# A change to a kernel

A Trainium2 kernel in raw Bass. Each change is traced through the code before it is run; then its result is given, and at the end why.

## The inputs

From the reference program:

~~~python
kernel_name = 'mk_gnn_resnorm_d2_gnn_r8_ab39b9'
~~~

The reference program's inputs, by name, type and shape:

~~~text
x: float32 [1024, 512]
src: int32 [16384]
dst: int32 [16384]
edge_weight: float32 [16384]
L0_gnn_W_gcn: float32 [2, 512, 512]
L0_gnn_b_gcn: float32 [2, 512]
L0_gnn_W_mlp: float32 [2, 512, 512]
L0_gnn_b_mlp: float32 [2, 512]
L1_gnn_W1: float32 [512, 512]
L1_gnn_b1: float32 [512]
L1_gnn_W2: float32 [512, 512]
L1_gnn_b2: float32 [512]
~~~

## The kernel

This version passes the check below. Parts that the changes do not touch are left out, as marked.

~~~python
from contextlib import ExitStack
import concourse.bass as bass
from concourse import mybir
F32 = mybir.dt.float32
F32R = mybir.dt.float32r
BF16 = mybir.dt.bfloat16
I32 = mybir.dt.int32
ALU = mybir.AluOpType
ACT = mybir.ActivationFunctionType
AX = mybir.AxisListType
P = 128
BANK = 512
SLOPE = 0.01
EPS = 1e-5
WINDOW = 12
REGION = 52
PITCH = 64
SLACK = 16
G = 16
R = 2
def gnn_resnorm(nc, x, src, dst, weight, wg, bg, wm, bm, w1, b1, w2, b2, out):
    N, D = x.shape
    E = src.shape[0]
    NB = N // P
    KD = D // P
    CH = E // P
    HALF = NB // 2
    COLS = NB * WINDOW
    NR = -(-(N - WINDOW + 1) // REGION)
    PER = E // N
    assert D == BANK and CH == P and N == 2 * BANK and NB == 8 and KD == 4 and CH * PER == N * PER * CH // N
    STEP = N // CH
    closing = [min(CH - 1, -(-(REGION * (r + 1) + SLACK) // STEP) - 1) for r in range(NR)]
# ... lines 34 to 36 left out
    AHEAD = 5
    LATE_END = NR - 1 - AHEAD
    BOUNDARIES = [(1, 4), (5, 8), (9, 12), (13, 14), (15, 16), (17, 19)]
# ... lines 40 to 45 left out
    NBATCH = len(BATCHES)
    batch_of = {b: n for n, (b, _) in enumerate(BATCHES)}
    with ExitStack() as ctx:
        start = (nc.sbuf_base + 31) // 32 * 32
        KB = 1024
        ADJ, ATH, B1, B2, WA, WB, SM = (start + k * KB for k in (0, 64, 96, 128, 160, 176, 192))
        SIZES = {F32: 4, F32R: 4, I32: 4, BF16: 2}
        cursor = {}
        def at(name, region, shape, dtype):
            size = SIZES[dtype]
            for n in shape[1:]:
                size *= n
            offset = cursor.get(region, region)
            cursor[region] = offset + (size + 31) // 32 * 32
            return nc.alloc_sbuf_tensor_at(name, shape, dtype, offset=offset)
        def again(region, skip=0):
            cursor[region] = region + skip
# ... lines 63 to 67 left out
        wgt_high = at("wgt_high", ATH, [P, KD, D], F32R)
        wgt_low = at("wgt_low", ATH, [P, KD, D], F32R)
        wm_high = at("wm_high", ATH, [P, KD, D], F32R)
        wm_raw = at("wm_raw", ATH, [P, KD, D], F32)
        cursor[ATH] -= 4 * KD * D
        wm_low = at("wm_low", ATH, [P, KD, D], F32R)
# ... lines 74 to 131 left out
        wm_next = at("wm_next", WB, [P, KD, D], F32)
# ... lines 133 to 135 left out
        ident = at("ident", SM, [P, P], F32)
# ... lines 137 to 147 left out
        LATE = cursor[SM]
# ... lines 149 to 153 left out
        HW = cursor[SM]
# ... lines 155 to 173 left out
        def columns(n):
            used[0] += n
            assert used[0] <= 200
            return small[:, used[0] - n:used[0]]
        deg, dinv, dis, power = columns(8), columns(8), columns(8), columns(8)
# ... lines 179 to 181 left out
        pidx, base_low, base_high, base = columns(1), columns(1), columns(1), columns(1)
        over_high, over_low, spill, off, off_sum = columns(1), columns(1), columns(1), columns(1), columns(1)
        ones_col = columns(1)
        bounds, jumps, jumped = columns(NR - 1), columns(NR - 1), columns(NR - 1)
        max_row = small[0:1, 199:200]
        psum = ctx.enter_context(nc.psum_tensor("psum", [P, 8, BANK], F32))
        flat = psum.rearrange("p b n -> p (b n)")
        FILL, WIDE = (5, 6, 7), (4, 5, 6, 7)
        ring = []
        fillers = {3: [("wgt0", 0, 1)], 7: [("wgt0", 1, 1), ("wgt0", 2, 1)],
                   15: [("wgt0", 3, 1)], 27: [("wc0", 0, 0), ("wc0", 0, 1)], 31: [("wc0", 1, 0), ("wc0", 1, 1)],
                   34: [("wc0", 2, 0)], 40: [("wc0", 2, 1), ("wc0", 3, 0)], 47: [("wc0", 3, 1), ("bias0", 0, 1)], 53: [("biasb0", 0, 1), ("wgt1", 0, 1)],
                   60: [("wgt1", 1, 1), ("wgt1", 2, 1)], 66: [("wgt1", 3, 1)], 73: [("bias1", 0, 1)],
                   79: [("biasb1", 0, 1), ("wc1", 0, 0)], 86: [("wc1", 0, 1)], 92: [("wc1", 1, 0)],
                   99: [("wc1", 1, 1)], 105: [("wc1", 2, 0)], 112: [("wc1", 2, 1)],
                   CH - 1: [("wc1", 3, 0), ("wc1", 3, 1)]}
        stops = sorted(set(closing) | set(fillers))
        filling = [(name, i) for c in sorted(fillers) for name, i, part in fillers[c] if part]
        loads = [0, 16, 28, 35, 41, 48, 61, 74, 80, 87, 93, 100, 106, 113]
        assert all(c - 1 in fillers for c in loads[1:])
        loads = dict(zip(loads, loads[1:] + [CH]))
        ring += [("prep", 0, 5), ("prep", 1, 6), ("prep", 2, 7), ("prep", 3, 4), ("prep", 4, 4), ("deg", 0, 4)]
        n_fill = [0]
        def in_ring(name, i, banks):
            ring.append((name, i, banks[n_fill[0] % len(banks)]))
            n_fill[0] += 1
        for name, i in filling:
            in_ring(name, i, FILL)
        for j in range(NB):
            in_ring("at", j, FILL)
        n_fill[0] = 0
# ... lines 213 to 222 left out
        def bank(name, i=0):
            return psum[:, place[(name, i)], :]
        def buffer_of(n):
            return max(0, n - 2) % 3
        def first_of(n):
            return BATCHES[n][0] if n < 3 else 0
        def copies(r):
            return sum(4 if q % 2 else 2 for q in range(r + 1))
        def ends_at(kind, b0, b1):
            if b0 > LATE_END:
                return late_ends[:, kind, :, b0 - LATE_END - 1:b1 - LATE_END, :]
            return bass.AP(tensor=(cnt if kind else adj), offset=REGION * (b0 + AHEAD) + WINDOW,
                           ap=[[NB * N, P], [N, NB], [REGION, b1 + 1 - b0], [1, WINDOW]])
        sem = lambda name: ctx.enter_context(nc.semaphore(name))
        dst_in, src_in, w_in = sem("dst_in"), sem("src_in"), sem("w_in")
        x_in, x_again_in = sem("x_in"), sem("x_again_in")
        wg_in, wm_in = sem("wg_in"), sem("wm_in")
        bg_in, bm_in, b1_in, b2_in = sem("bg_in"), sem("bm_in"), sem("b1_in"), sem("b2_in")
        w1_in, w2_in = sem("w1_in"), sem("w2_in")
        consts = sem("consts")
        prep = sem("prep")
        ident_ready = sem("ident_ready")
        edge_ready = sem("edge_ready")
        prep_done = sem("prep_done")
        low_high_ready, column_ready, weights_ready = sem("low_high_ready"), sem("column_ready"), sem("weights_ready")
        off_ready, spill_ready, flag_ready = sem("off_ready"), sem("spill_ready"), sem("flag_ready")
# ... lines 249 to 275 left out
        def deg_bank_free(eng):
            eng.wait_ge(deg_ready, 1)
        block = ctx.enter_context(nc.Block())
        @block.sync
        def _(sp):
            rows, by_k = "(c e) -> c e", "(k p) n -> p k n"
            sp.dma_start(dst_i[:], dst.rearrange(rows, e=P)).then_inc(dst_in, 16)
            sp.dma_start(src_i[:], src.rearrange(rows, e=P)).then_inc(src_in, 16)
            sp.dma_start(w_e[:], weight.rearrange(rows, e=P)).then_inc(w_in, 16)
            sp.dma_start(wg_raw[:], wg[0].rearrange(by_k, p=P)).then_inc(wg_in, 16)
            sp.dma_start(wm_raw[:], wm[0].rearrange(by_k, p=P)).then_inc(wm_in, 16)
            with nc.allow_non_contiguous_dma(reason="bias columns"):
                sp.dma_start(bg_raw[:], bg[0].rearrange("(k p) -> p k", p=P)).then_inc(bg_in, 16)
                sp.dma_start(b1_t, b1.rearrange("(k p) -> p k", p=P)).then_inc(b1_in, 16)
            sp.dma_start(bias_rows[2:3, :], bm[0:1, :]).then_inc(bm_in, 16)
            sp.wait_ge(done["wgt0"], KD)
            sp.dma_start(wg_raw[:], wg[1].rearrange(by_k, p=P)).then_inc(wg_in, 16)
            sp.dma_start(wm_next[:], wm[1].rearrange(by_k, p=P)).then_inc(wm_in, 16)
            sp.wait_ge(bg_split, 1)
            with nc.allow_non_contiguous_dma(reason="bias columns"):
                sp.dma_start(bg_raw[:], bg[1].rearrange("(k p) -> p k", p=P)).then_inc(bg_in, 16)
            sp.wait_ge(done["biasb0"], 1)
            sp.dma_start(bias_rows[2:3, :], bm[1:2, :]).then_inc(bm_in, 16)
            sp.wait_ge(done["biasb1"], 1)
            sp.dma_start(x_raw[:], x.rearrange(by_k, p=P)).then_inc(x_in, 16)
            sp.wait_ge(done["h1"], 2 * KD)
            sp.dma_start(xs[:], x.rearrange(by_k, p=P)).then_inc(x_again_in, 16)
            sp.wait_ge(done["h2"], NB)
            sp.dma_start(w1_raw[:], w1.rearrange(by_k, p=P)).then_inc(w1_in, 16)
            sp.dma_start(w2_raw[:], w2.rearrange(by_k, p=P)).then_inc(w2_in, 16)
            sp.wait_ge(taken["h2"], NB)
            sp.dma_start(bias_bc[:], b2.rearrange("(a n) -> a n", a=1).broadcast_to([P, D])).then_inc(b2_in, 16)
            for b in range(NB):
                sp.wait_ge(out_ready, b + 1)
                sp.dma_start(out[b * P:(b + 1) * P, :], xs[:, b, :]).then_inc(stored, 16)
            sp.wait_ge(stored, 16 * NB)
        @block.gpsimd
        def _(pool):
            loose = dict(allow_small_or_imprecise_dtypes=True)
            pool.iota(ramp[:], [[1, P]], base=0, channel_multiplier=0, **loose).then_inc(consts, 1)
            pool.iota(pidx, [[0, 1]], base=0, channel_multiplier=1, **loose).then_inc(consts, 1)
            pool.iota(base_low, [[0, 1]], base=-SLACK, channel_multiplier=STEP, **loose).then_inc(consts, 1)
            pool.iota(base_high, [[0, 1]], base=SLACK, channel_multiplier=STEP, **loose).then_inc(consts, 1)
            pool.iota(bounds, [[REGION, NR - 1]], base=REGION, channel_multiplier=0, **loose).then_inc(consts, 1)
            pool.memset(jumps[:, 0::2], float(2 * BANK - REGION)).then_inc(consts, 1)
            pool.memset(jumps[:, 1::2], float(-2 * BANK - REGION)).then_inc(consts, 1)
            pool.iota(ramp4[:], [[0, 4], [1, P]], base=0, channel_multiplier=0, **loose).then_inc(consts, 1)
            pool.memset(none[:], 0.0).then_inc(consts, 1)
            pool.memset(power, -0.5).then_inc(consts, 1)
            pool.memset(ones3[:], 1.0).then_inc(consts, 1)
            pool.memset(ones_col, 1.0).then_inc(consts, 1)
            def split_bg(l):
                pool.wait_ge(bg_in, 16 * (l + 1))
                if l == 1:
                    pool.wait_ge(done["bias0"], 1)
                pool.tensor_copy(bg_parts[:, :, 0], bg_raw[:]).then_inc(bg_high, 1)
                pool.wait_ge(bg_high, l + 1)
                pool.tensor_tensor(bg_parts[:, :, 1], bg_raw[:], bg_parts[:, :, 0].bitcast(F32),
                                   ALU.subtract).then_inc(bg_split, 1)
            def to_power(safe, res, count):
                pool.tensor_tensor(res, safe, power[:, 0:count], ALU.pow).then_inc(pow_ready, 1)
# ... lines 337 to 340 left out
            def add_loops(counts, read):
                diag = bass.AP(tensor=counts, offset=0, ap=[[NB * N, P], [N + P, NB], [1, P]])
                pool.tensor_tensor(diag, diag.bitcast(F32), ident[:].unsqueeze(1).broadcast_to([P, NB, P]),
                                   ALU.add).then_inc(diag_added, 1)
                pool.wait_ge(diag_added, 1)
                pool.tensor_tensor(cnt_sums[:], read[:, 0, :], read[:, 1, :], ALU.add).then_inc(sums_added, 1)
                for h in range(2, NB):
                    pool.wait_ge(sums_added, h - 1)
                    pool.tensor_tensor(cnt_sums[:], cnt_sums[:], read[:, h, :], ALU.add).then_inc(sums_added, 1)
# ... lines 350 to 359 left out
            def to_rstd(b, count):
                pool.wait_ge(var_ready, count)
                r = rstd[:, 2 * (b % 2):2 * (b % 2) + 2]
                pool.tensor_tensor(r[:, 1:2], r[:, 0:1], power[:, 0:1], ALU.pow).then_inc(rstd_ready, 1)
# ... lines 364 to 372 left out
        def _(act):
            def copy(dest, source, **kw):
                return act.activation(dest, source, ACT.Copy, **kw)
            act.wait_ge(prep_done, 1)
            copy(tables[:, 0:2].rearrange("p a c r -> p (a c) r"),
                 bank("prep", 0)[:, 0:2 * P].unsqueeze(2).broadcast_to([P, 2 * P, R]))\
                .then_inc(low_high_ready, 1)
            act.wait_ge(prep_done, 4)
            copy(tables[:, 2], bank("prep", 3)[:, 0:P].unsqueeze(2).broadcast_to([P, P, R])).then_inc(column_ready, 1)
            def split_wm(l):
                act.wait_ge(wm_in, 16 * (l + 1))
                if l == 1:
                    act.wait_ge(done["bias0"], 1)
                for k in range(KD):
                    copy(wm_high[:, k, :], (wm_next if l else wm_raw)[:, k, :]).then_inc(wm_high_ready, 1)
            def evacuate(r):
                d0 = REGION * r
                slot = psum[:, 2 * (r % 2):2 * (r % 2) + 2, :].rearrange("p k (h d) -> p k h d", d=PITCH)
                act.wait_ge(region_done, r + 1)
                if r % 2 == 0:
                    d1 = min(d0 + PITCH, N)
                else:
                    d1 = min(d0 + REGION, N)
                for n, (b0, b1) in enumerate(BOUNDARIES):
                    if b0 + AHEAD == r:
                        act.wait_ge(head_added, 2 * (n + 1))
                lead = WINDOW if r % 2 else 0
                copy(adj[:, :, d0 + lead:d1], slot[:, 0, :, lead:d1 - d0]).then_inc(evacuated, 1)
                copy(cnt[:, :, d0 + lead:d1], slot[:, 1, :, lead:d1 - d0]).then_inc(evacuated, 1)
                if r % 2:
                    last = min(r + 1, NR - 1)
                    for kind in range(2):
                        ends = bass.AP(tensor=psum, offset=(2 * (r % 2) + kind) * BANK,
                                       ap=[[8 * BANK, P], [PITCH, NB], [REGION, last + 1 - r], [1, WINDOW]])
                        copy(ends_at(kind, r, last), ends).then_inc(evacuated, 1)
            def upper_fill(name, i):
                act.wait_ge(done[name], i + 1)
                if name.startswith("biasb"):
                    if name == "biasb0":
                        copy(bias_t, bank(name)[:, 0:KD]).then_inc(taken[name], 1)
                    else:
                        copy(bias_bc[:], bank(name)).then_inc(taken[name], 1)
                elif name.startswith("bias"):
                    if name == "bias1":
                        act.wait_ge(done["biasb0"], 1)
                    copy(bias_rows[0:2, :], bank(name)[0:2, :]).then_inc(taken[name], 1)
                else:
                    dest = {"wgt0": wgt_high, "wgt1": wgt_high, "wc0": wca_high, "wc1": wcb_high}[name]
                    copy(dest[:, i, :], bank(name, i)).then_inc(high_made[name], 1)
            split_wm(0)
            for c in stops:
                if c in closing:
                    evacuate(closing.index(c))
                for name, i, part in fillers.get(c, []):
                    if part:
                        upper_fill(name, i)
                if c == 47:
                    split_wm(1)
            def upper_at(name, h, j):
                act.wait_ge(done[name], j + 1)
                if name == "at" and j == 0:
                    act.wait_ge(done["wc1"], KD)
                copy(at_high[:, h * HALF:(h + 1) * HALF, j * P:(j + 1) * P],
                     bank(name, j).rearrange("p (b n) -> p b n", b=HALF)).then_inc(high_made[name], 1)
            def upper_x(j):
                if j == 0:
                    act.wait_ge(x_in, 16)
                    act.wait_ge(dinv_ready, 1)
                copy(x_high[:, j, :], x_raw[:, j, :], scale=dinv[:, j:j + 1]).then_inc(x_high_made, 1)
# ... lines 442 to 454 left out
            def bias_row(n):
                act.wait_ge(taken["h1"], n + 1)
                act.activation(tmp[:, n % 3, :], tmp[:, n % 3, :], ACT.Identity,
                               bias=bias_t[:, n % KD:n % KD + 1]).then_inc(h1_biased, 1)
            def upper_row(n):
                h, f = divmod(n, KD)
                act.wait_ge(leaked, n + 1)
                copy(h1_high[:, f, h * BANK:(h + 1) * BANK], tmp[:, n % 3, :]).then_inc(row_high, 1)
# ... lines 463 to 498 left out
        def _(pe):
            order = {(name, i): n for n, (name, i, _) in enumerate(ring)}
            def claim(name, i=0):
                b = place[(name, i)]
                for other, k, c in reversed(ring[:order[(name, i)]]):
                    if c == b:
                        if other == "prep":
                            if k in (0, 3):
                                pe.wait_ge(low_high_ready if k == 0 else column_ready, 1)
                            elif k == 1:
                                pe.wait_ge(weights_ready, 3)
                            else:
                                pe.wait_ge(off_ready if k == 2 else flag_ready, 1)
                        elif other == "deg":
                            deg_bank_free(pe)
                        else:
                            pe.wait_ge(freed[other], k + 1)
                        break
                return psum[:, b, :]
            def turn(dest, blocks):
                for n, b in enumerate(blocks):
                    ins = pe.transpose(dest[:, n * P:(n + 1) * P], b, ident[:])
                return ins
            def split_product(dest, stationary, moving, first=True, end=True, ready=None):
                pairs = []
                for k, ((sh, sl), (mh, ml)) in enumerate(zip(stationary, moving)):
                    pairs += [(k, sh, mh)]
                    pairs += [(k, sl, mh)] if sl is not None else []
                    pairs += [(k, sh, ml)] if ml is not None else []
                seen = -1
                for n, (k, s, m) in enumerate(pairs):
                    if ready is not None and k != seen:
                        ready(k)
                        seen = k
                    ins = pe.matmul(dest, s, m, start=first and n == 0, stop=end and n == len(pairs) - 1,
                                    skip_group_check=True)
                return ins
            pe.wait_ge(ident_ready, 1)
            pe.wait_ge(edge_ready, 2)
            turn(bank("prep", 0), [lo_f[:], hi_f[:]]).then_inc(prep_done, 1)
            pe.wait_ge(w_in, 16)
            turn(bank("prep", 1), [w_e[:]]).then_inc(prep_done, 1)
            pe.wait_ge(edge_ready, 3)
            pe.transpose(bank("prep", 2)[0:1, 0:P], off, ident[:]).then_inc(prep_done, 1)
            pe.wait_ge(edge_ready, 4)
            turn(bank("prep", 3), [col_f[:]]).then_inc(prep_done, 1)
            most = max(n - c for c, n in loads.items())
            regs = [pe.alloc_register(f"off{j}") for j in range(2 * most)]
            offsets = {}
            def load_offsets(c0):
                turns = list(loads).index(c0) % 2
                own = regs[turns * most:turns * most + loads[c0] - c0]
                pe.load(own, off_row[0:1, c0:loads[c0]])
                for j, r in enumerate(own):
                    offsets[c0 + j] = pe.snap(r, min_val=0, max_val=2 * BANK + REGION - 1)
            def window(c, kind):
                return flat[:, bass.ds(offsets[c] + kind * BANK, BANK)]\
                    .rearrange("p (h d) -> p h d", d=PITCH)[:, :, 0:WINDOW]
# ... lines 557 to 569 left out
            def where(c):
                n = max(k for k, (b, _) in enumerate(BATCHES) if b <= c)
                return buffer_of(n), c - BATCHES[n][0] + first_of(n)
            def chunk(c):
                buf, own = where(c)
                stationary = sel[buf][:, own, :]
                for k in range(4):
                    moving = hot[buf][:, k, own, :].rearrange("p (h d) -> p h d", d=WINDOW)
                    ins = pe.matmul(window(c, 1 if k == 0 else 0), stationary, moving,
                                    start=False, stop=False, skip_group_check=True)
                return ins
            def degree(c):
                buf, own = where(c)
                return pe.matmul(bank("deg")[:, 0:3 * NB].rearrange("p (a h) -> p a h", a=3), sel[buf][:, own, :],
                                 hw[:, :, c, :],
                                 start=(c == 0), stop=(c == CH - 1), skip_group_check=True)
            def filler(name, i, part):
                b = bank(name, i) if name.startswith("wc") and part else claim(name, i)
                if name.startswith("wgt"):
                    l = int(name[-1])
                    if i == 0:
                        pe.wait_ge(wg_in, 16 * (l + 1))
                    ins = turn(b, [wg_raw[:, m, i * P:(i + 1) * P] for m in range(KD)])
                elif name.startswith("wc"):
                    l = int(name[-1])
                    s = slice(i * P, (i + 1) * P)
                    if i == 0 and part == 0:
                        pe.wait_ge(wm_low_ready, KD * (l + 1))
                        pe.wait_ge(low_made[f"wgt{l}"], KD)
                    ks = range(part * KD // 2, (part + 1) * KD // 2)
                    ins = split_product(b, [(wgt_high[:, k, s], wgt_low[:, k, s]) for k in ks],
                                        [(wm_high[:, k, :], wm_low[:, k, :]) for k in ks],
                                        first=(part == 0), end=(part == 1))
                elif name.startswith("biasb"):
                    l = int(name[-1])
                    pe.wait_ge(bm_in, 16 * (l + 1))
                    pe.wait_ge(taken[f"bias{l}"], 1)
                    if l == 0:
                        for f in range(KD):
                            ins = pe.matmul(b[:, f:f + 1], bias_rows[:, f * P:(f + 1) * P], ones3[:, 0:1],
                                            start=True, stop=True)
                    else:
                        ins = pe.matmul(b, ones3[:], bias_rows[:], start=True, stop=True)
                else:
                    l = int(name[-1])
                    pe.wait_ge(bg_split, l + 1)
                    pe.wait_ge(wm_low_ready, KD * (l + 1))
                    for k in range(KD):
                        for n, m in enumerate((wm_high, wm_low)):
                            ins = pe.matmul(b[0:2, :], bg_parts[:, k, :], m[:, k, :], start=(k == 0 and n == 0),
                                            stop=(k == KD - 1 and n == 1))
                if part:
                    ins.then_inc(done[name], 1)
            pe.wait_ge(consts, 12)
            pe.wait_ge(off_ready, 1)
            pe.wait_ge(column_ready, 1)
            load_offsets(0)
            LATE_HW = 35
            for c in range(CH):
                if c in batch_of:
                    pe.wait_ge(made, 5 * (batch_of[c] + 1))
# ... lines 631 to 634 left out
                if c in closing:
                    ins.then_inc(region_done, 1)
                if c >= LATE_HW:
                    ins = degree(c)
                    if c + 1 in batch_of:
                        ins.then_inc(batch_used, 1)
                    if c == CH - 1:
                        ins.then_inc(loop_done, 1)
                if c == LATE_HW - 1:
                    pe.wait_ge(flag_ready, 1)
                    pe.wait_ge(hw_made, 1)
                    for k in range(LATE_HW):
                        ins = degree(k)
                        if k + 1 in batch_of:
                            ins.then_inc(batch_used, 1)
                for name, i, part in fillers.get(c, []):
                    filler(name, i, part)
                if c + 1 in loads:
                    load_offsets(c + 1)
                if c == 27:
                    pe.wait_ge(spill_ready, 1)
                    b = claim("prep", 4)
                    pe.transpose(b[0:1, P:2 * P], base, ident[:])
                    pe.transpose(b[0:1, 0:P], spill, ident[:]).then_inc(prep_done, 1)
                if c == closing[5]:
                    uncovered = pe.value_load(flags[0:1, 0:1], min_val=0, max_val=1)
            with pe.If(uncovered > 0):
                pe.wait_ge(gen_ready, 1)
                for n, b in enumerate((dst_f, gen_src, w_e)):
                    ins = pe.transpose(psum[:, 0, n * P:(n + 1) * P], b[:], ident[:])
                ins.then_inc(gen_turned, 1)
                with pe.Fori(0, 2 * NB) as t:
                    with pe.Fori(0, CH) as c:
                        pe.wait_ge(gen_ready, t * CH + c + 2)
                        for kind in range(2):
                            ins = pe.matmul(psum[:, kind, :], gen_sel[:], gen_hot[:, kind, :], start=True, stop=True)
# ... lines 671 to 674 left out
            def turn_adjacency(name, h, j):
                if name == "at":
                    last = min(NR - 1, (P * (j + 1) - 1) // REGION)
                    pe.wait_ge(head_added, 2 * (1 + min(n for n, (_, b1) in enumerate(BOUNDARIES) if b1 >= last)))
                turn(claim(name, j), [adj[:, hb, j * P:(j + 1) * P] for hb in range(h * HALF, (h + 1) * HALF)])\
                    .then_inc(done[name], 1)
            def at_parts(h, j):
                s, c = slice(h * HALF, (h + 1) * HALF), slice(j * P, (j + 1) * P)
                return at_high[:, s, c], at_low[:, s, c]
            def spread(name, h, scales):
                b = claim(name, h)
                for n in range(HALF):
                    hb = h * HALF + n
                    ins = pe.matmul(b[:, n * P:(n + 1) * P], scales[:, hb:hb + 1].broadcast_to([P, P]), ident[:],
                                    start=True, stop=True)
                ins.then_inc(done[name], 1)
# ... lines 691 to 710 left out
            for f in range(KD):
                s = slice(f * P, (f + 1) * P)
                split_product(claim("g1_b", f), [(x_high[:, j, s], x_low[:, j, s]) for j in range(NB)],
                              [at_parts(1, j) for j in range(NB)],
                              ready=(lambda j: pe.wait_ge(low_made["at_b"], j + 1)) if f == 0 else None)\
                    .then_inc(done["g1_b"], 1)
            pe.wait_ge(sums_added, NB - 1)
# ... lines 718 to 721 left out
            def feature_rows(name, wh, wl, gh, gl, ready):
                for n in range(2 * KD):
                    h, f = divmod(n, KD)
                    s, c = slice(f * P, (f + 1) * P), slice(h * BANK, (h + 1) * BANK)
                    split_product(claim(name, n), [(wh[:, k, s], wl[:, k, s]) for k in range(KD)],
                                  [(gh[:, k, c], gl[:, k, c]) for k in range(KD)],
                                  ready=ready(h) if f == 0 else None).then_inc(done[name], 1)
            def node_rows(name, hh, hl, wh, wl, rows):
                for i in range(NB):
                    s = slice(i * P, (i + 1) * P)
                    split_product(claim(name, i), [(hh[:, k, s], hl[:, k, s]) for k in range(KD)],
                                  [(wh[:, k, :], wl[:, k, :]) for k in range(KD)],
                                  ready=(lambda k: pe.wait_ge(row_low, rows + KD * (i // HALF) + k + 1))
                                  if i % HALF == 0 else None).then_inc(done[name], 1)
            pe.wait_ge(low_made["wc0"], KD)
            feature_rows("h1", wca_high, wca_low, g1_high, g1_low,
                         lambda h: lambda k: pe.wait_ge(low_made["g1_b" if h else "g1_a"], k + 1))
            pe.wait_ge(low_made["wc1"], KD)
            node_rows("y1", h1_high, h1_low, wcb_high, wcb_low, 0)
            pe.wait_ge(pow_ready, 2)
            for h in range(2):
                spread("disb", h, dis)
            for i in range(NB):
                s = slice(i * P, (i + 1) * P)
                split_product(claim("h2", i), [(at_high[:, i, j * P:(j + 1) * P], at_low[:, i, j * P:(j + 1) * P])
                                               for j in range(NB)],
                              [(y1_high[:, j, :], y1_low[:, j, :]) for j in range(NB)],
                              ready=(lambda j: pe.wait_ge(low_made["y1"], j + 1)) if i == 0 else None)\
                    .then_inc(done["h2"], 1)
            def gather_rows(exact):
# ... lines 752 to 765 left out
            def sum_rows(exact):
                for i in range(NB):
                    s = slice(i * P, (i + 1) * P)
                    if exact:
                        ops = [(cnt[:, j, s], None) for j in range(NB)], \
                              [(y3_high[:, j, :], y3_low[:, j, :]) for j in range(NB)]
                    else:
                        ops = [(cnt_all[:, j, s], None) for j in range(NB)], \
                              [(y3_high[:, j, :].bitcast(F32), y3_low[:, j, :].bitcast(F32)) for j in range(NB)]
                    split_product(claim("h4", i), *ops,
                                  ready=(lambda j: pe.wait_ge(low_made["y3"], j + 1)) if i == 0 else None)\
                        .then_inc(done["h4"], 1)
# ... lines 778 to 791 left out
        def _(dve):
            steps = {"prep": 0, "norm": 0}
            def then(ins):
                steps["prep"] += 1
                ins.then_inc(prep, 1)
                return steps["prep"]
            def after(count):
                dve.wait_ge(prep, count)
# ... lines 800 to 821 left out
            after(b)
            dve.tensor_tensor(off, off_sum, base, ALU.add).then_inc(edge_ready, 1)
            after(a)
            dve.wait_ge(edge_ready, 2)
            dve.scalar_tensor_tensor(out=col_f[:], in0=hi_f[:], scalar=float(WINDOW), in1=rel_f[:],
                                     op0=ALU.mult, op1=ALU.add).then_inc(edge_ready, 1)
            dve.wait_ge(prep_done, 2)
            wt = bank("prep", 1)[:, 0:P]
            twice = lambda t: t.unsqueeze(2).broadcast_to([P, P, R])
            a = then(dve.tensor_copy(tables[:, 3], twice(wt)))
            after(a)
            a = then(dve.tensor_tensor(w_rest[:], wt, tables[:, 3, :, 0], ALU.subtract))
            dve.wait_ge(prep_done, 3)
            dve.tensor_copy(off_row[:], bank("prep", 2)[0:1, 0:P]).then_inc(off_ready, 1)
            after(a)
            a = then(dve.tensor_copy(tables[:, 4], twice(w_rest[:])))
            after(a)
            dve.tensor_tensor(tables[:, 5], twice(w_rest[:]), tables[:, 4], ALU.subtract).then_inc(weights_ready, 3)
            def make(n, k):
                b, count = BATCHES[n]
                buf, own = buffer_of(n), first_of(n)
                pairs = lambda t: t.rearrange("p c (w r) -> p c w r", r=R)
                column = lambda t, width: tables[:, t, b:b + count, :].unsqueeze(2)\
                    .broadcast_to([P, count, width // R, R])
                counting = lambda width: pairs(ramp4[:, 0:1, 0:width].broadcast_to([P, count, width]))
                sums = lambda kind: pairs(hot[buf][:, kind, own:own + count, :])
                if k == 0:
                    if n >= 5:
                        dve.wait_ge(batch_used, n - 2)
                    ins = dve.tensor_tensor(pairs(sel[buf][:, own:own + count, :]), counting(P), column(0, P),
                                            ALU.is_equal)
                elif k == 1:
                    ins = dve.tensor_tensor(sums(0), counting(COLS), column(2, COLS), ALU.is_equal)
                else:
                    dve.wait_ge(made, 5 * n + 2)
                    ins = dve.tensor_tensor(sums(k - 1), sums(0), column(k + 1, COLS), ALU.mult)
                ins.then_inc(made, 1)
            def make_hw():
                pairs = lambda t: t.rearrange("p c (w r) -> p c w r", r=R)
                column = lambda t: tables[:, t].unsqueeze(2).broadcast_to([P, CH, NB // R, R])
                term = lambda n: pairs(hw[:, n])
                a = then(dve.tensor_tensor(term(2), pairs(ramp4[:, 0:1, 0:NB].broadcast_to([P, CH, NB])), column(1),
                                           ALU.is_equal))
                after(a)
                then(dve.tensor_tensor(term(0), term(2), column(3), ALU.mult))
                b = then(dve.tensor_tensor(term(1), term(2), column(4), ALU.mult))
                after(b)
                dve.tensor_tensor(term(2), term(2), column(5), ALU.mult).then_inc(hw_made, 1)
            def check_windows():
                a = then(dve.tensor_reduce(over_high, rel_f[:], AX.X, ALU.max))
                b = then(dve.tensor_reduce(over_low, rel_f[:], AX.X, ALU.min))
                after(a)
                a = then(dve.tensor_scalar(over_high, over_high, float(1 - WINDOW), None, ALU.add))
                after(a)
                dve.scalar_tensor_tensor(out=spill, in0=over_low, scalar=-1.0, in1=over_high,
                                         op0=ALU.mult, op1=ALU.max).then_inc(spill_ready, 1)
            def take_flag():
                dve.wait_ge(prep_done, 5)
                b = then(dve.tensor_copy(base_row[:], bank("prep", 4)[0:1, P:2 * P]))
                a = then(dve.tensor_copy(step_row[:, P - 1:P], bank("prep", 4)[0:1, 0:1]))
                after(b)
                b = then(dve.tensor_tensor(step_row[:, 0:P - 1], base_row[:, 1:P], base_row[:, 0:P - 1], ALU.subtract))
                after(a)
                after(b)
                a = then(dve.tensor_scalar(step_row[:, 0:P - 1], step_row[:, 0:P - 1], float(-WINDOW), None, ALU.add))
                after(a)
                a = then(dve.tensor_tensor(step_row[:], step_row[:], bank("prep", 4)[0:1, 0:P], ALU.max))
                after(a)
                a = then(dve.tensor_reduce(max_row, step_row[:], AX.X, ALU.max))
                after(a)
                dve.tensor_scalar(flags[0:1, 0:1], max_row, 0.0, None, ALU.is_gt).then_inc(flag_ready, 1)
            dve.wait_ge(consts, 8)
            dve.wait_ge(low_high_ready, 1)
# ... lines 895 to 899 left out
            def add_ends(n):
                b0, b1 = BOUNDARIES[n]
                dve.wait_ge(evacuated, copies(b1))
                for kind, sums in enumerate((adj, cnt)):
                    into = bass.AP(tensor=sums, offset=REGION * b0,
                                   ap=[[NB * N, P], [N, NB], [REGION, b1 + 1 - b0], [1, WINDOW]])
                    ends = ends_at(kind, b0, b1)
                    if kind:
                        dve.tensor_tensor(into, into.bitcast(F32), ends.bitcast(F32), ALU.add).then_inc(head_added, 1)
                    else:
                        dve.tensor_tensor(into, into, ends, ALU.add).then_inc(head_added, 1)
            def lower(name, i, dest, tile, high, scale=1.0):
                dve.wait_ge(high_made[name], i + 1)
                dve.scalar_tensor_tensor(out=dest, in0=tile, scalar=scale, in1=high.bitcast(F32),
                                         op0=ALU.mult, op1=ALU.subtract).then_inc(low_made[name], 1)
            def lower_fill(name, i):
                parts = {"wgt0": (wgt_high, wgt_low), "wgt1": (wgt_high, wgt_low), "wc0": (wca_high, wca_low),
                         "wc1": (wcb_high, wcb_low)}
                if name in parts:
                    high, low = parts[name]
                    lower(name, i, low[:, i, :], bank(name, i), high[:, i, :])
            def lower_wm(l):
                for k in range(KD):
                    dve.wait_ge(wm_high_ready, KD * l + k + 1)
                    dve.tensor_tensor(wm_low[:, k, :], (wm_next if l else wm_raw)[:, k, :],
                                      wm_high[:, k, :].bitcast(F32), ALU.subtract).then_inc(wm_low_ready, 1)
            def make_all(n):
                for k in range(5):
                    make(n, k)
            make_all(1)
            make_all(2)
            for i in range(3):
                lower_fill("wgt0", i)
            make_all(3)
            lower_wm(0)
            lower_fill("wgt0", 3)
            check_windows()
            make_all(4)
            lower_fill("wc0", 0)
            dve.wait_ge(spill_ready, 1)
            make_hw()
            take_flag()
            lower_fill("wc0", 1)
            make_all(5)
            lower_fill("wc0", 2)
            add_ends(0)
            lower_fill("wc0", 3)
            make_all(6)
            lower_fill("wgt1", 0)
            lower_wm(1)
            add_ends(1)
            make(7, 0)
            lower_fill("wgt1", 1)
            lower_fill("wgt1", 2)
            for k in range(1, 5):
                make(7, k)
            lower_fill("wgt1", 3)
            make_all(8)
            add_ends(2)
            lower_fill("wc1", 0)
            make_all(9)
            lower_fill("wc1", 1)
            uncovered = dve.value_load(flags[0:1, 0:1], min_val=0, max_val=1)
            add_ends(3)
            add_ends(4)
            lower_fill("wc1", 2)
            def step(ins):
                steps["norm"] += 1
                ins.then_inc(norm, 1)
                dve.wait_ge(norm, steps["norm"])
            dve.wait_ge(loop_done, 1)
            step(dve.tensor_reduce(deg, bank("deg")[:, 0:3 * NB].rearrange("p (a h) -> p h a", a=3), AX.X, ALU.add))
            step(dve.tensor_scalar(deg_pos, deg, 0.0, None, ALU.is_gt))
            dve.tensor_scalar(deg_safe, deg, 1.2e-38, None, ALU.max).then_inc(deg_ready, 1)
            add_ends(5)
            with dve.If(uncovered > 0):
# ... lines 976 to 1014 left out
            def lower_at(name, h, j):
                s, c = slice(h * HALF, (h + 1) * HALF), slice(j * P, (j + 1) * P)
                lower(name, j, at_low[:, s, c], bank(name, j).rearrange("p (b n) -> p b n", b=HALF), at_high[:, s, c])
            def lower_x(j):
                dve.wait_ge(x_high_made, j + 1)
                dve.scalar_tensor_tensor(out=x_low[:, j, :], in0=x_raw[:, j, :], scalar=dinv[:, j:j + 1],
                                         in1=x_high[:, j, :].bitcast(F32), op0=ALU.mult, op1=ALU.subtract)\
                    .then_inc(x_low_made, 1)
# ... lines 1023 to 1044 left out
            def scale_row(name, n):
                r = rows[0]
                rows[0] += 1
                h = n // KD
                dve.wait_ge(done[name], n + 1)
                if r >= 3:
                    dve.wait_ge(row_low, r - 2)
                dve.tensor_tensor(tmp[:, r % 3, :], bank(name, n), col_scale[:, h * BANK:(h + 1) * BANK],
                                  ALU.mult).then_inc(taken[name], 1)
            def lower_row(dest, high, n):
                r = rows[1]
                rows[1] += 1
                h, f = divmod(n, KD)
                c = slice(h * BANK, (h + 1) * BANK)
                dve.wait_ge(row_high, r + 1)
                dve.tensor_tensor(dest[:, f, c], tmp[:, r % 3, :], high[:, f, c].bitcast(F32),
                                  ALU.subtract).then_inc(row_low, 1)
            dve.wait_ge(taken["dinvb"], 2)
            def leak_row(n):
                row = tmp[:, n % 3, :]
                dve.wait_ge(h1_biased, n + 1)
                dve.scalar_tensor_tensor(out=row, in0=row, scalar=SLOPE, in1=row, op0=ALU.mult,
                                         op1=ALU.max).then_inc(leaked, 1)
# ... lines 1068 to 1079 left out
            def moments(b, z):
                st, mv = stats[:, 6 * (b % 2):6 * (b % 2) + 6], mean_var[:, 2 * (b % 2):2 * (b % 2) + 2]
                step(dve.bn_stats(st, z))
                step(dve.bn_aggr(mv, st))
                dve.tensor_scalar(rstd[:, 2 * (b % 2):2 * (b % 2) + 1], mv[:, 1:2], EPS, None, ALU.add)\
                    .then_inc(var_ready, 1)
            def normalize(b, z, count):
                dve.wait_ge(rstd_ready, count)
                return dve.tensor_scalar(xs[:, b, :], z, mean_var[:, 2 * (b % 2):2 * (b % 2) + 1],
                                         rstd[:, 2 * (b % 2) + 1:2 * (b % 2) + 2], ALU.subtract, ALU.mult)
            def shift_of(b):
                dve.wait_ge(rstd_ready, b + 1)
                if b >= 2:
                    dve.wait_ge(x1_ready, b - 1)
                dve.scalar_tensor_tensor(out=shift[:, b % 2:b % 2 + 1], in0=mean_var[:, 2 * (b % 2):2 * (b % 2) + 1],
                                         scalar=-1.0, in1=rstd[:, 2 * (b % 2) + 1:2 * (b % 2) + 2],
                                         op0=ALU.mult, op1=ALU.mult).then_inc(shift_ready, 1)
            def z_of(b):
                return tmp[:, b % 3, :]
            def lower_x1(b):
                dve.wait_ge(x1_high_made, b + 1)
                dve.scalar_tensor_tensor(out=x1_low[:, b, :], in0=xs[:, b, :], scalar=dis[:, b:b + 1],
                                         in1=x1_high[:, b, :].bitcast(F32), op0=ALU.mult, op1=ALU.subtract)\
                    .then_inc(x1_low_made, 1)
# ... lines 1104 to 1123 left out
            def lower_w(high_sem, low_sem, raw, high, low):
                for k in range(KD):
                    dve.wait_ge(high_sem, k + 1)
                    dve.tensor_tensor(low[:, k, :], raw[:, k, :], high[:, k, :].bitcast(F32),
                                      ALU.subtract).then_inc(low_sem, 1)
# ... lines 1129 to 1151 left out
INPUTS = ["x", "src", "dst", "edge_weight", "L0_gnn_W_gcn", "L0_gnn_b_gcn", "L0_gnn_W_mlp", "L0_gnn_b_mlp",
          "L1_gnn_W1", "L1_gnn_b1", "L1_gnn_W2", "L1_gnn_b2"]
def kernel(**inputs):
# ... lines 1155 to 1159 left out
    for name in INPUTS:
        a = np.ascontiguousarray(inputs[name])
        arrays[f"in_{name}"] = a
        args.append(nc.dram_tensor(f"in_{name}", a.shape, mybir.dt.from_np(a.dtype), kind="ExternalInput").ap())
    out = nc.dram_tensor("out", inputs["x"].shape, F32, kind="ExternalOutput").ap()
# ... lines 1165 to 1168 left out
~~~

## The check

Each version is built for the chip and then run in the instruction-level simulator with its race detector on. The run must end, and the outputs must be finite and agree with the reference within bounds. A version can fail by a data race, a semaphore race, a deadlock, NaN or inf, wrong values, a read of memory that it has not written, or a refusal by the build. The simulator fills memory that was never written with NaN and refuses most reads of bytes that still belong to an earlier tile. The race detector takes semaphore waits and drains, with what follows from them, as order. Queue order serves between TensorE's matmuls and transposes, except in the row-tile case below; on another engine it does not order a compute instruction's write after an earlier compute instruction's read, whatever the distance. It also counts as data races, when nothing orders them, two engines on one PSUM bank and 32-partition quadrant, reads included; two matmuls from different row tiles of one tiling mode into one bank and quadrant; and two Pool instructions in which different Q7 cores both read or both write the same 16 partitions, the cores being counted from each operand's start partition. A wait on an engine's compute instruction covers its earlier compute instructions. Most reads of SBUF or PSUM bytes last written under another tensor's name are refused, padding included.

## Change 1, to the kernel above

~~~diff
--- before.py
+++ after.py
@@ -188,19 +188,19 @@
         flat = psum.rearrange("p b n -> p (b n)")
         FILL, WIDE = (5, 6, 7), (4, 5, 6, 7)
         ring = []
-        fillers = {3: [("wgt0", 0, 1)], 7: [("wgt0", 1, 1), ("wgt0", 2, 1)],
-                   15: [("wgt0", 3, 1)], 27: [("wc0", 0, 0), ("wc0", 0, 1)], 31: [("wc0", 1, 0), ("wc0", 1, 1)],
-                   34: [("wc0", 2, 0)], 40: [("wc0", 2, 1), ("wc0", 3, 0)], 47: [("wc0", 3, 1), ("bias0", 0, 1)], 53: [("biasb0", 0, 1), ("wgt1", 0, 1)],
-                   60: [("wgt1", 1, 1), ("wgt1", 2, 1)], 66: [("wgt1", 3, 1)], 73: [("bias1", 0, 1)],
-                   79: [("biasb1", 0, 1), ("wc1", 0, 0)], 86: [("wc1", 0, 1)], 92: [("wc1", 1, 0)],
-                   99: [("wc1", 1, 1)], 105: [("wc1", 2, 0)], 112: [("wc1", 2, 1)],
-                   CH - 1: [("wc1", 3, 0), ("wc1", 3, 1)]}
+        fillers = {3: [("wgt0", 0, 0, KD)], 7: [("wgt0", 1, 0, KD), ("wgt0", 2, 0, KD)], 15: [("wgt0", 3, 0, KD)],
+                   27: [("wc0", 0, 0, KD)], 31: [("wc0", 1, 0, KD), ("prep", 4, 0, KD)], 34: [("wc0", 2, 0, 2)],
+                   40: [("wc0", 2, 2, KD), ("wc0", 3, 0, 2)], 47: [("wc0", 3, 2, KD), ("bias0", 0, 0, KD)],
+                   53: [("biasb0", 0, 0, KD), ("wgt1", 0, 0, KD), ("wgt1", 1, 0, KD)],
+                   60: [("wgt1", 2, 0, KD), ("wgt1", 3, 0, KD)], 66: [("bias1", 0, 0, KD)],
+                   73: [("biasb1", 0, 0, KD), ("wc1", 0, 0, 2)], 79: [("wc1", 0, 2, KD)], 86: [("wc1", 1, 0, 2)],
+                   92: [("wc1", 1, 2, KD)], 99: [("wc1", 2, 0, 2)], 105: [("wc1", 2, 2, 3)], 112: [("wc1", 2, 3, KD)],
+                   CH - 1: [("wc1", 3, 0, KD)]}
         stops = sorted(set(closing) | set(fillers))
-        filling = [(name, i) for c in sorted(fillers) for name, i, part in fillers[c] if part]
-        loads = [0, 16, 28, 35, 41, 48, 61, 74, 80, 87, 93, 100, 106, 113]
-        assert all(c - 1 in fillers for c in loads[1:])
+        filling = [(name, i) for c in sorted(fillers) for name, i, k0, k1 in fillers[c] if k1 == KD]
+        loads = [0, 16, 28, 35, 41, 48, 54, 61, 67, 74, 80, 87, 93, 100, 106, 113, 121]
         loads = dict(zip(loads, loads[1:] + [CH]))
-        ring += [("prep", 0, 5), ("prep", 1, 6), ("prep", 2, 7), ("prep", 3, 4), ("prep", 4, 4), ("deg", 0, 4)]
+        ring += [("prep", 0, 5), ("prep", 1, 6), ("prep", 2, 7), ("prep", 3, 4), ("deg", 0, 4)]
         n_fill = [0]
         def in_ring(name, i, banks):
             ring.append((name, i, banks[n_fill[0] % len(banks)]))
@@ -419,12 +419,13 @@
                 else:
                     dest = {"wgt0": wgt_high, "wgt1": wgt_high, "wc0": wca_high, "wc1": wcb_high}[name]
                     copy(dest[:, i, :], bank(name, i)).then_inc(high_made[name], 1)
-            split_wm(0)
             for c in stops:
                 if c in closing:
                     evacuate(closing.index(c))
-                for name, i, part in fillers.get(c, []):
-                    if part:
+                if c == closing[1]:
+                    split_wm(0)
+                for name, i, k0, k1 in fillers.get(c, []):
+                    if k1 == KD and name != "prep":
                         upper_fill(name, i)
                 if c == 47:
                     split_wm(1)
@@ -583,8 +584,13 @@
                 return pe.matmul(bank("deg")[:, 0:3 * NB].rearrange("p (a h) -> p a h", a=3), sel[buf][:, own, :],
                                  hw[:, :, c, :],
                                  start=(c == 0), stop=(c == CH - 1), skip_group_check=True)
-            def filler(name, i, part):
-                b = bank(name, i) if name.startswith("wc") and part else claim(name, i)
+            def filler(name, i, k0, k1):
+                b = claim(name, i) if k0 == 0 else bank(name, i)
+                if name == "prep":
+                    pe.wait_ge(spill_ready, 1)
+                    pe.transpose(b[0:1, P:2 * P], base, ident[:])
+                    pe.transpose(b[0:1, 0:P], spill, ident[:]).then_inc(prep_done, 1)
+                    return
                 if name.startswith("wgt"):
                     l = int(name[-1])
                     if i == 0:
@@ -593,13 +599,12 @@
                 elif name.startswith("wc"):
                     l = int(name[-1])
                     s = slice(i * P, (i + 1) * P)
-                    if i == 0 and part == 0:
+                    if i == 0 and k0 == 0:
                         pe.wait_ge(wm_low_ready, KD * (l + 1))
                         pe.wait_ge(low_made[f"wgt{l}"], KD)
-                    ks = range(part * KD // 2, (part + 1) * KD // 2)
-                    ins = split_product(b, [(wgt_high[:, k, s], wgt_low[:, k, s]) for k in ks],
-                                        [(wm_high[:, k, :], wm_low[:, k, :]) for k in ks],
-                                        first=(part == 0), end=(part == 1))
+                    ins = split_product(b, [(wgt_high[:, k, s], wgt_low[:, k, s]) for k in range(k0, k1)],
+                                        [(wm_high[:, k, :], wm_low[:, k, :]) for k in range(k0, k1)],
+                                        first=(k0 == 0), end=(k1 == KD))
                 elif name.startswith("biasb"):
                     l = int(name[-1])
                     pe.wait_ge(bm_in, 16 * (l + 1))
@@ -618,7 +623,7 @@
                         for n, m in enumerate((wm_high, wm_low)):
                             ins = pe.matmul(b[0:2, :], bg_parts[:, k, :], m[:, k, :], start=(k == 0 and n == 0),
                                             stop=(k == KD - 1 and n == 1))
-                if part:
+                if k1 == KD:
                     ins.then_inc(done[name], 1)
             pe.wait_ge(consts, 12)
             pe.wait_ge(off_ready, 1)
@@ -641,22 +646,17 @@
                     if c == CH - 1:
                         ins.then_inc(loop_done, 1)
                 if c == LATE_HW - 1:
-                    pe.wait_ge(flag_ready, 1)
                     pe.wait_ge(hw_made, 1)
                     for k in range(LATE_HW):
                         ins = degree(k)
                         if k + 1 in batch_of:
                             ins.then_inc(batch_used, 1)
-                for name, i, part in fillers.get(c, []):
-                    filler(name, i, part)
+                for name, i, k0, k1 in fillers.get(c, []):
+                    filler(name, i, k0, k1)
                 if c + 1 in loads:
                     load_offsets(c + 1)
-                if c == 27:
-                    pe.wait_ge(spill_ready, 1)
-                    b = claim("prep", 4)
-                    pe.transpose(b[0:1, P:2 * P], base, ident[:])
-                    pe.transpose(b[0:1, 0:P], spill, ident[:]).then_inc(prep_done, 1)
-                if c == closing[5]:
+                if c == closing[8]:
+                    pe.wait_ge(flag_ready, 1)
                     uncovered = pe.value_load(flags[0:1, 0:1], min_val=0, max_val=1)
             with pe.If(uncovered > 0):
                 pe.wait_ge(gen_ready, 1)
@@ -928,36 +928,40 @@
                     make(n, k)
             make_all(1)
             make_all(2)
-            for i in range(3):
-                lower_fill("wgt0", i)
-            make_all(3)
+            make(3, 0)
+            lower_fill("wgt0", 0)
+            for k in range(1, 5):
+                make(3, k)
+            lower_fill("wgt0", 1)
+            lower_fill("wgt0", 2)
             lower_wm(0)
             lower_fill("wgt0", 3)
+            make_all(4)
             check_windows()
-            make_all(4)
-            lower_fill("wc0", 0)
             dve.wait_ge(spill_ready, 1)
             make_hw()
+            lower_fill("wc0", 0)
             take_flag()
+            make_all(5)
             lower_fill("wc0", 1)
-            make_all(5)
             lower_fill("wc0", 2)
             add_ends(0)
+            make_all(6)
             lower_fill("wc0", 3)
-            make_all(6)
-            lower_fill("wgt1", 0)
             lower_wm(1)
+            for i in range(2):
+                lower_fill("wgt1", i)
+            make_all(7)
+            for i in range(2, KD):
+                lower_fill("wgt1", i)
             add_ends(1)
-            make(7, 0)
-            lower_fill("wgt1", 1)
-            lower_fill("wgt1", 2)
-            for k in range(1, 5):
-                make(7, k)
-            lower_fill("wgt1", 3)
             make_all(8)
+            make(9, 0)
+            make(9, 1)
             add_ends(2)
+            for k in range(2, 5):
+                make(9, k)
             lower_fill("wc1", 0)
-            make_all(9)
             lower_fill("wc1", 1)
             uncovered = dve.value_load(flags[0:1, 0:1], min_val=0, max_val=1)
             add_ends(3)
~~~

### Trace

1. Hunks in order.
 - `fillers` gets `(name, i, k0, k1)` entries. Several fillers move, `prep 4` becomes a filler at c=31, `loads` gains 54, 67 and 121 and loses its assert, and `ring` loses the fixed `("prep", 4, 4)`.
 - ACT: `split_wm(0)` moves behind `evacuate(1)`, and the loop skips `prep`.
 - PE `filler`: claims when `k0 == 0`, handles `prep`, and slices `wc` products by k range.
 - PE loop: `flag_ready` moves from c=34 to `closing[8]`, and the c=27 block goes.
 - DVE: `make`, `lower_fill`, `lower_wm`, `add_ends` and `check_windows` are reordered.

2. Stops. STEP = 8 and NR = ceil(1013/52) = 20. `closing` is 8, 14, 21, 27, 34, 40, 47, 53, 60, 66, 73, 79, 86, 92, 99, 105, 112, 118, 125, 127. So `closing[1]`=14 and `closing[8]`=60.

3. Banks, by running `in_ring` over (5,6,7).
 - wgt0: 5,6,7,5. wc0 0: 6, wc0 1: 7, prep 4: 5, wc0 2: 6, wc0 3: 7.
 - bias0: 5, biasb0: 6, wgt1: 7,5,6,7, bias1: 5, biasb1: 6, wc1: 7,5,6,7.
 - That is 21 entries, so `at 0` starts on 5.
 - Claims are made in this same order, since each name's k0=0 part comes before the next claim of its bank. `wc0 2` opens at c=34 and closes at c=40 on bank 6, and no other entry uses bank 6 between. `wc1 2` is open from 99 to 112, also alone on bank 6.

4. Does a split product restart its sum? `first=(k0 == 0)` with `n == 0` gives `start` only on the first matmul. For `wc1 2` the ranges are 0–2, 2–3 and 3–4: start in the first, stop in the third, all four k's covered. Window matmuls stay in banks 0–3: the largest offset 1075 + 512 + 7·64 + 11 = 2046 is below 2048. The PSUM page says a first matmul clears bits only in its own bank and quadrants, so the open sum survives.

5. `prep 4` on bank 5. Is the bank free? `claim` finds `wgt0 3` and waits `freed["wgt0"]` for 4. The definition of `freed` is not printed. The next claimant, bias0 at c=47, finds `prep 4` and takes `pe.wait_ge(off_ready if k == 2 else flag_ready, 1)` with flag_ready. `take_flag` reads the bank in steps chained by `after(...)` ahead of the `flag_ready` increment, so that wait covers every read. DVE reads after `prep_done` 5, which the second transpose raises; TensorE matmuls complete in order, so the first transpose is covered too.

6. The c=34 `flag_ready` wait is gone. Does the `deg` bank lose its guard? That wait protected bank 4 from the old `prep 4`. Bank 4's last reader is now ACT's copy of `prep 3`, and `pe.wait_ge(column_ready, 1)` stands before the loop. `degree` writes after it, and `hw_made` is still waited. Closed.

7. `value_load(flags...)` at c=60 follows its own `flag_ready` wait, so `flags` is written first. It is used only in the `If`s after the loop.

8. Offsets. The new `loads` differences are 16,12,7,6,7,6,7,6,7,6,7,6,7,6,7,8,7; `most` is 16, so 32 registers as before. Consecutive groups alternate halves. `load_offsets(121)` runs at c=120, before c=121 uses it, and without a filler there nothing is missing. Every group boundary is loaded by `if c + 1 in loads`.

9. `split_wm(0)` at c=14. Cycle question: DVE runs batches 1–3 and `lower_fill("wgt0", 0..2)`, then `lower_wm(0)` waits `wm_high_ready`. ACT gives it after `region_done` 2, at c=14. The passing order needed `wgt0 3` (c=15) before batch 4, so batches through 3 cover c=15. PE needs neither wm nor batch 4 until then. `wm_low` lies exactly on `wm_raw` (the cursor steps back 8192 bytes), and DVE's k write waits `KD * l + k + 1`, after ACT's read of that k; DVE's own read is elementwise at the same address. No cycle and no overwrite.

10. `make(3, 0)` ahead of `lower_fill("wgt0", 0)`: n=3 has no `batch_used` wait and uses buffer 1 for the first time. `made` reaches 16, and `make(3, 2)` waits 17 after `make(3, 1)`. Order is kept.

11. DVE at c=27–47.
 - `check_windows` precedes `make_hw` with `spill_ready` waited, so aliasing of `rel_f` keeps its guard. PE at c=31 needs only that increment.
 - `lower_fill("wc0", 0)` needs c=27, whose `wm_low_ready` 4 and `low_made["wgt0"]` 4 are already given.
 - `take_flag` needs c=31. The old order had wc0 1 (c=31) before batch 5, so batch 5 begins at 32 or later. Then `make(5, 0)` waits `batch_used` 3, from the catch-up at c=34, which now needs only `hw_made`; `make_hw` precedes it.
 - PE's claim of wc0 3 (c=40, bank 7) needs `wc0 1` lowered, which follows batch 5.

12. Middle trips.
 - Old wc0 3 (c=47) came before batch 6, so batch 6 starts at 48 or later. `add_ends(0)` needs copies(4)=14, from c=34, and gives ACT's `head_added` 2 for evacuate(6) at c=47.
 - `make(6, 0)` waits `batch_used` 4, old batches only. `lower_wm(1)` needs `done["bias0"]` at c=47, so wm parts are not overwritten under wc0 3 or bias0.
 - At c=53 biasb0 waits `taken["bias0"]`, and wgt1 1 claims bank 5 after bias0.
 - Batch 7 came after wgt1 2 (c=60), so it starts at 61 or later; now it needs only c=53.

13. Late trips.
 - wgt1 2 and 3 (c=60) and `add_ends(1)` (evacuate 8, c=60) precede batch 8, which by the old order starts at 67 or later. `head_added` 4 is then ready for evacuate(10), c=73.
 - bias1 at c=66 claims bank 5 after wgt1 1, lowered already. biasb1 at 73 claims bank 6 after wgt1 2.
 - `make(9, 0)` waits `batch_used` 7, the end of batch 6, reachable with batches through 8 made. `add_ends(2)` needs evacuate 12 (c=86), and old batch 9 came after that same add, so it starts at 87 or later. `made` stays in order: 46, 47, then 48–50.
 - wc1 0 (c=79) is lowered before wc1 3 claims bank 7 at c=127. `add_ends(3)` gives 8 before evacuate(18), c=125, needing only evacuate 14, c=99.

14. Can the `x_raw` load arrive too early? It waits `done["biasb1"]`, now c=73. biasb1 still follows all wgt1 transposes and, through bias1's `wm_low_ready` 8, the reads of `wm_next`. Its placement is in lines left out and is not guessed at.

15. Weighing. No unclosed wait cycle or unguarded bank was met. The riskiest new access is the `prep 4` transpose pair in bank 5; `claim`'s `freed["wgt0"]` wait and the `flag_ready` wait before bias0 close it. The remaining doubt lies in hidden aliasing and batch sizes. The forecast is a pass.

Verdict before the run: it passes the check (chance of passing: 85 in 100).

### Result

The version failed with a semaphore race.

~~~text
SemaphoreRace: SP (I-144) increments semaphore 106:wm_in from 16 to 32 and is not ordered after Activation (I-318)'s wait for it >= 16, which can be met by SP (I-138) (incremented it to 16) and also by this update: on hardware the wait may pass after either.
~~~

## Trying a fix

The message concerns counts: SP I-144, the `wm_next` load, raises `wm_in` from 16 to 32, and ACT I-318, the wait for 16 in `split_wm(0)`, may still be open. I-138 is the first `wm_raw` load. SP issues I-144 after `done["wgt0"]` reaches 4. Before the change ACT ran `split_wm(0)` ahead of every `upper_fill`, so the claim of bank 5 for `wgt0 3`, which waits for `wgt0 0` to be freed (likely by DVE's lowering, after ACT's high copy), put that load behind ACT's wait. The move of `split_wm(0)` behind `evacuate(1)` leaves `wgt0 0` to 2 without it. SP needs an order after the wait. Waiting on `wm_in` itself would also do, but `wm_high_ready` at KD restores the old order after the copies too. The reloads on `wg_in`, `bg_in` and `bm_in` still follow their first waits through `done["wgt0"]`, `bg_split` and `done["biasb0"]`.

~~~diff
--- before.py
+++ after.py
@@ -291,4 +291,5 @@
             sp.wait_ge(done["wgt0"], KD)
             sp.dma_start(wg_raw[:], wg[1].rearrange(by_k, p=P)).then_inc(wg_in, 16)
+            sp.wait_ge(wm_high_ready, KD)
             sp.dma_start(wm_next[:], wm[1].rearrange(by_k, p=P)).then_inc(wm_in, 16)
             sp.wait_ge(bg_split, 1)
~~~

The first four `wm_high_ready` increments follow ACT's wait for 16, so the second load can no longer meet it. ACT reaches them after `region_done` 2 and needs only loads SP issued earlier, while the increments from 5 on need the load itself, so no cycle arises. The wait takes no memory or bank. The remaining risk is a second fault hidden by the first, in the earlier `x_raw` load or left-out aliases; a pass is likelier. Chance of passing: 82 in 100.

The patched version passed the check.

The run confirms that SP's wait removes the semaphore race; the patched version was not run on a chip. The patch cures the fault but adds more order than needed: a wait for one `wm_high_ready` increment would do, where `KD` also holds the `wm_next` load behind ACT's last three copies. That the old order is restored rests on the left-out definition of `freed`, a guess.

## Why change 1 failed

The rule is in the message, and the DMA page of the Trainium skill agrees: two DMAs in flight on one semaphore can pass a wait early. Before the change, the place of `split_wm(0)` ahead of ACT's loop protected these lines, by the same reading of the left-out `freed`. In the failing version nothing on SP's path requires `wm[0]` to have landed, so a chip could split stale `wm_raw` bytes (not run).

The trace in hindsight. Step 9 went wrong. It examined the move of `split_wm(0)` and closed with "No cycle and no overwrite", testing only deadlock and the sharing of `wm_low` with `wm_raw`. It never asked which other increment could meet the moved wait, though the printed code shows two SP loads on that semaphore and the gate between them.

Step 14 looked at SP's later `x_raw` load and passed over the `wm_next` load, whose ordering had changed. Step 15's "No unclosed wait cycle or unguarded bank was met" is true as far as it goes, but leaves out shared semaphores altogether. Its "The remaining doubt lies in hidden aliasing and batch sizes" and its forecast of a pass were wrong: the fault lay in printed lines.

The stops, banks and load groups of steps 2, 3 and 8 recount correctly.

To carry over. When a wait moves later on its engine and its semaphore is raised by more than one DMA, follow the gate of the next DMA backwards to see whether it still passes through an instruction after that wait, or through one that is ordered after the first load's completion; if neither, hold the next DMA until the wait or the first load is known to be done, or give the two loads separate semaphores.
